# A change to a kernel

A Trainium2 kernel in raw Bass. Each change is traced through the code before it is run; then its result is given, and at the end why.

## The inputs

From the reference program:

~~~python
kernel_name = 'mk_cond_resid_d1_seqx_r2_4d1124'
_drawn_inputs = setup_inputs
def setup_inputs(seed: int=0):
    np.random.seed(seed)
    _w = jnp.asarray
    def _rec_inputs():
        import jax
        import jax.numpy as jnp
        _rk = jax.random.key(seed)
        x = 8.748e-05 + 1 * jax.random.normal(jax.random.fold_in(_rk, 1), (8, 512, 1024), jnp.float32)
        _lenS = 512 - jax.random.randint(jax.random.fold_in(_rk, 7), (8,), 0, max(1, 512 // 4) + 1, jnp.int32)
        _lenS2 = 512 - jax.random.randint(jax.random.fold_in(_rk, 8), (8,), 0, max(1, 512 // 4) + 1, jnp.int32)
        cond_2048 = -9.80646e-05 + 1.00041 * jax.random.normal(jax.random.fold_in(_rk, 11), (8, 1024), jnp.float32)
        return (x, cond_2048)
    x, cond_2048 = _rec_inputs()
    def _L0_cond_setup():
        import jax, jax.numpy as jnp
        import numpy as np
        DT = 0.01
        EPSILON = 0.08
        ALPHA = 0.7
        BETA = 0.8
        CLAMP = 20.0
        B, T, N = (128, 128, 1024)
        def _derivative(q, p, drive, coupling, bias):
            i_couple = jnp.tanh(q) @ coupling.T
            dq = q - q ** 3 / 3.0 - p + drive + i_couple + bias
            dp = EPSILON * (q + ALPHA - BETA * p)
            return (dq, dp)
        def _rk4_step(q, p, drive, coupling, bias):
            dq1, dp1 = _derivative(q, p, drive, coupling, bias)
            dq2, dp2 = _derivative(q + 0.5 * DT * dq1, p + 0.5 * DT * dp1, drive, coupling, bias)
            dq3, dp3 = _derivative(q + 0.5 * DT * dq2, p + 0.5 * DT * dp2, drive, coupling, bias)
            dq4, dp4 = _derivative(q + DT * dq3, p + DT * dp3, drive, coupling, bias)
            q_next = q + DT / 6.0 * (dq1 + 2 * dq2 + 2 * dq3 + dq4)
            p_next = p + DT / 6.0 * (dp1 + 2 * dp2 + 2 * dp3 + dp4)
            q_next = jnp.clip(q_next, -CLAMP, CLAMP)
            p_next = jnp.clip(p_next, -CLAMP, CLAMP)
            return (q_next, p_next)
        key = jax.random.key(seed)
        k1, k2, k3, k4 = jax.random.split(key, 4)
        return {'q0': jax.random.normal(k1, (B, N), dtype=jnp.float32), 'p0': jax.random.normal(k2, (B, N), dtype=jnp.float32), 'input_drive_seq': jax.random.normal(k3, (B, T, N), dtype=jnp.float32), 'coupling': jax.random.normal(k4, (N, N), dtype=jnp.float32) * 0.01, 'bias': jnp.zeros((N,), dtype=jnp.float32)}
    _L0_cond_all = _L0_cond_setup()
    _L0_cond_in = {k: v for k, v in _L0_cond_all.items() if k in ('coupling', 'bias')}
    del _L0_cond_all
    return {'x': x, 'cond_2048': cond_2048, 'L0_cond_coupling': _L0_cond_in['coupling'], 'L0_cond_bias': _L0_cond_in['bias']}
def setup_inputs(seed=0):
    import zlib
    import numpy as np
    out = dict(_drawn_inputs(seed))
    spreads = {'L0_cond_bias': (0.0, 0.1)}
    factors = {}
    for name, (base, spread) in spreads.items():
        noise = np.random.default_rng([zlib.crc32(name.encode()), seed]).standard_normal(out[name].shape)
        drawn = base * np.exp(spread * noise) if base else spread * noise
        out[name] = jnp.asarray(drawn.astype(out[name].dtype))
    for name, factor in factors.items():
        out[name] = (out[name] * factor).astype(out[name].dtype)
    return out
~~~

## The kernel

This version passes the check below. Lines that stand in the diff are not repeated here, as marked.

~~~python
from contextlib import ExitStack
import concourse.bass as bass
from concourse import mybir
F32 = mybir.dt.float32
BF16 = mybir.dt.bfloat16
ALU = mybir.AluOpType
ACT = mybir.ActivationFunctionType
AX_X = mybir.AxisListType.X
DT = 0.01
EPSILON = 0.08
ALPHA = 0.7
BETA = 0.8
CLAMP = 20.0
P = 128
PARTS = 3
STAGES = 4
AHEAD = [0.5 * DT, 0.5 * DT, DT, DT / 6.0]
# ... lines 18 to 25 stand in the diff
    HALF = 512
    assert P % B == 0 and T % STEPS == 0 and N % HALF == 0 and N == 2 * HALF
    x_rows = x.rearrange("b (k t) n -> k t b n", t=STEPS)
    out_rows = out.rearrange("b (k t) n -> k t b n", t=STEPS)
    def rows(tile):
        return tile[:, :]
    ctx = ExitStack()
    with ctx:
        def sbuf(name, shape, dtype=F32):
            return ctx.enter_context(nc.sbuf_tensor(name, shape, dtype))
        def psum(name, cols=HALF):
            return ctx.enter_context(nc.psum_tensor(name, [P, cols], F32))
        def sem(name):
            return ctx.enter_context(nc.semaphore(name))
        identity = sbuf("identity", [P, P])
        ones = sbuf("ones", [P, P])
        coupling_rows = sbuf("coupling_rows", [P, CH, N])
        cond_rows = sbuf("cond_rows", [B, N])
        bias_rows = sbuf("bias_rows", [CH, P])
        bias_col = sbuf("bias_col", [P, CH])
        whole = [sbuf(f"whole{i}", [P, HALF]) for i in range(2)]
        left = [sbuf(f"left{i}", [P, HALF]) for i in range(2)]
        weights = [sbuf(f"weights{k}", [P, CH, N], BF16) for k in range(PARTS)]
        act_words = sbuf("act_words", [P, CH, PARTS, B])
        act_parts = act_words[:, :, :, :].rearrange("p c k b -> p (c k b)").bitcast(BF16)
        Q = [sbuf(f"Q{s}", [P, CH, B]) for s in range(STAGES)]
        R = [sbuf(f"R{s}", [P, CH, B]) for s in range(STAGES)]
        drive_less_p = [sbuf(f"drive_less_p{s}", [P, CH, B]) for s in range(STAGES)]
        ahead = [sbuf(f"ahead{s}", [P, CH, B]) for s in range(STAGES)]
        current = [sbuf(f"current{s}", [P, CH, B]) for s in range(STAGES)]
# ... lines 56 to 63 stand in the diff
        dp_twice = sbuf("dp_twice", [P, CH, B])
        dp_most = sbuf("dp_most", [P, CH, B])
        dp_all = sbuf("dp_all", [P, CH, B])
        p_step = [sbuf(f"p_step{s}", [P, CH, B]) for s in range(STAGES)]
        p_unclipped = sbuf("p_unclipped", [P, CH, B])
        dq_part = [sbuf(f"dq_part{s}", [P, CH, B]) for s in range(STAGES - 1)]
        dq = [sbuf(f"dq{s}", [P, CH, B]) for s in range(STAGES - 1)]
        dq_mid = sbuf("dq_mid", [P, CH, B])
        dq_three = sbuf("dq_three", [P, CH, B])
        dq_most = sbuf("dq_most", [P, CH, B])
        x_in = [sbuf(f"x_in{i}", [P, N]) for i in range(2)]
# ... lines 75 to 97 stand in the diff
        dp_mid_ready, dp_twice_ready, dp_most_ready = sem("dp_mid_ready"), sem("dp_twice_ready"), sem("dp_most_ready")
        dp_all_ready, p_unclipped_ready = sem("dp_all_ready"), sem("p_unclipped_ready")
        dq_part_ready, dq_ready, dq_mid_ready = sem("dq_part_ready"), sem("dq_ready"), sem("dq_mid_ready")
        dq_three_ready, dq_most_ready = sem("dq_three_ready"), sem("dq_most_ready")
        block = ctx.enter_context(nc.Block())
        def for_blocks(eng, run):
            run(0, 0, True, False)
            run(1, 1, True, False)
            with eng.Fori(1, BLOCKS // 2 - 1) as pair:
                run(pair * 2, 0, True, True, pair)
                run(pair * 2 + 1, 1, True, True, pair)
            run(BLOCKS - 2, 0, True, True)
# ... lines 110 to 116 stand in the diff
        def _(eng):
            for c in range(CH):
                eng.dma_start(coupling_rows[:, c, :], coupling[c * P:(c + 1) * P, :]).then_inc(coupling_loaded, 16)
            eng.dma_start(cond_rows[:, :], cond).then_inc(small_loaded, 16)
            eng.dma_start(bias_rows[:, :], bias.rearrange("(c p) -> c p", p=P)).then_inc(small_loaded, 16)
            for k in range(2):
                eng.dma_start(rows(x_in[k]), x_rows[k]).then_inc(x_loaded[k], 16)
            def store(b, slot):
                eng.wait_ge(out_added, b * 2 + 3)
                eng.dma_start(out_rows[b], rows(x_out[slot])).then_inc(stored[slot], 16)
            def run(b, slot, has_next, has_done, pair=None):
                if pair is None:
                    pair = b // 2
                if has_done:
                    store(b - 2, slot)
                    eng.wait_ge(stored[slot], pair * 16)
                eng.dma_start(rows(x_out[slot]), x_rows[b]).then_inc(x_again[slot], 16)
                if not (isinstance(b, int) and b >= BLOCKS - 2):
                    eng.wait_ge(drive_turned, b + 1)
                    eng.dma_start(rows(x_in[slot]), x_rows[b + 2]).then_inc(x_loaded[slot], 16)
            for_blocks(eng, run)
            for slot in range(2):
                store(BLOCKS - 2 + slot, slot)
            for slot in range(2):
                eng.wait_ge(stored[slot], 16 * (BLOCKS // 2))
        @block.tensor
        def _(eng):
            def turn_drive(b, slot, pair):
                eng.wait_ge(x_loaded[slot], pair * 16 + 16)
                if not (isinstance(b, int) and b == 0):
                    eng.wait_ge(drive_ready, b * CH)
                for c in range(CH):
                    mm = eng.transpose(in_psum[c * P // HALF][:, c * P % HALF:c * P % HALF + P],
                                       x_in[slot][:, c * P:(c + 1) * P], identity[:, :])
                mm.then_inc(drive_turned, 1)
            def turn_trace(b, slot):
                eng.wait_ge(trace_done, (b + 1) * STEPS)
                eng.wait_ge(out_added, b * 2 + 1)
                for c in range(CH):
# ... lines 156 to 174 stand in the diff
                k, h = n // 2, n % 2
                if n >= 2:
                    eng.wait_ge(turned_copied, n - 1)
                for m in range(HALF // P):
                    mm = eng.transpose(in_psum[h][:, m * P:(m + 1) * P],
                                       coupling_rows[:, h * HALF // P + m, k * P:(k + 1) * P], identity[:, :])
                mm.then_inc(turned, 1)
            eng.wait_ge(small_loaded, 32)
            for c in range(CH):
                eng.transpose(out_psum[0][:, c * B:(c + 1) * B], cond_rows[:, c * P:(c + 1) * P],
                              identity[0:B, 0:B])
            eng.transpose(out_psum[1][:, 0:CH], bias_rows[:, :], identity[0:CH, 0:CH]).then_inc(start_turned, 1)
# ... lines 187 to 192 stand in the diff
                if has_next:
                    turn_drive(b + 1, 1 - slot, pair + slot)
                if has_done:
# ... lines 196 to 209 stand in the diff
        @block.scalar
        def _(eng):
            def take_drive(b, slot):
                eng.wait_ge(drive_turned, b + 1)
                for c in range(CH):
                    eng.activation(drive[slot][:, :, c, :],
                                   in_psum[c * P // HALF][:, c * P % HALF:c * P % HALF + P]
                                   .rearrange("p (t b) -> p t b", b=B),
                                   ACT.Identity, bias=bias_col[:, c:c + 1]).then_inc(drive_ready, 1)
            def tanh(g, q):
                a, z = GROUPS[g]
                eng.activation(act_words[:, a:z, 0, :], q[:, a:z, :], ACT.Tanh).then_inc(tanh_ready, 1)
            for n in range(2 * CH):
                eng.wait_ge(turned, n + 1)
# ... lines 224 to 231 stand in the diff
            def run(b, slot, has_next, has_done, pair=None):
                if has_next:
# ... lines 234 to 246 stand in the diff
        @block.gpsimd
        def _(eng):
            eng.memset(ones[:, :], 1.0).then_inc(ones_made, 1)
# ... lines 250 to 320 stand in the diff
            def split_rest(g, count):
                a, z = GROUPS[g]
                def halves(k):
                    return act_words[:, a:z, k, :].bitcast(BF16)[:, :, 1::2]
                eng.wait_ge(tanh_ready, count)
                eng.tensor_tensor(act_words[:, a:z, 1, :], act_words[:, a:z, 0, :], halves(0),
                                  ALU.subtract).then_inc(rest_ready, 1)
                eng.wait_ge(rest_ready, count)
                eng.tensor_tensor(act_words[:, a:z, 2, :], act_words[:, a:z, 1, :], halves(1),
                                  ALU.subtract).then_inc(parts_ready, 1)
            for n in range(2 * CH):
                k, h = n // 2, n % 2
                tile = (slice(None), k, slice(h * HALF, (h + 1) * HALF))
                eng.wait_ge(turned_copied, n + 1)
                eng.tensor_copy(weights[0][tile], upper(whole[h][:, :])).then_inc(weights_made, 1)
                eng.tensor_tensor(left[h][:, :], whole[h][:, :], upper(whole[h][:, :]),
                                  ALU.subtract).then_inc(left_made, 1)
                eng.wait_ge(left_made, n + 1)
                eng.tensor_copy(weights[1][tile], upper(left[h][:, :])).then_inc(weights_made, 1)
# ... lines 340 to 353 stand in the diff
                    pair = b // 2
                if has_done:
                    eng.wait_ge(x_again[slot], pair * 16)
                    eng.wait_ge(trace_turned, b - 1)
                    for h in range(2):
                        part = x_out[slot][:, h * HALF:(h + 1) * HALF]
# ... lines 360 to 414 stand in the diff
                eng.wait_ge(trace_turned, BLOCKS - 1 + slot)
                for h in range(2):
                    part = x_out[slot][:, h * HALF:(h + 1) * HALF]
                    eng.tensor_tensor(part, out_psum[h][:, :], part, ALU.add).then_inc(out_added, 1)
_INS = ["x", "cond_2048", "L0_cond_coupling", "L0_cond_bias"]
def kernel(**inputs):
    import numpy as np
    import concourse.bacc as bacc
    from concourse.bass_utils import run_bass_kernel_spmd
    nc = bacc.Bacc("TRN2", target_bir_lowering=False, num_devices=1)
    arrays = {f"in_{name}": np.ascontiguousarray(inputs[name]) for name in _INS}
    aps = [nc.dram_tensor(name, a.shape, mybir.dt.from_np(a.dtype), kind="ExternalInput").ap()
           for name, a in arrays.items()]
    out = nc.dram_tensor("out", inputs["x"].shape, F32, kind="ExternalOutput").ap()
    build(nc, *aps, out)
    return run_bass_kernel_spmd(nc, [arrays], core_ids=[0]).results[0]["out"]
~~~

## The check

Each version is built for the chip and then run in the instruction-level simulator with its race detector on. The run must end, and the outputs must be finite and agree with the reference within bounds. A version can fail by a data race, a semaphore race, a deadlock, NaN or inf, wrong values, a read of memory that it has not written, or a refusal by the build. The simulator fills memory that was never written with NaN and refuses most reads of bytes that still belong to an earlier tile.

## Change 1, to the kernel above

~~~diff
--- before.py
+++ after.py
@@ -18,8 +18,9 @@
 def build(nc: bass.Bass, x, cond, coupling, bias, out):
     B, T, N = x.shape
     CH = N // P
-    EARLY = 3
-    GROUPS = [(0, EARLY), (EARLY, CH)]
+    GROUPS = [(0, 3), (3, 5), (5, CH)]
+    G = len(GROUPS)
+    LANES = 32
     W = CH * B
     STEPS = P // B
     BLOCKS = T // STEPS
@@ -56,8 +57,11 @@
         square = [sbuf(f"square{s}", [P, CH, B]) for s in range(STAGES)]
         third = [sbuf(f"third{s}", [P, CH, B]) for s in range(STAGES)]
         cubic = [sbuf(f"cubic{s}", [P, CH, B]) for s in range(STAGES)]
+        known = [sbuf(f"known{s}", [P, CH, B]) for s in range(STAGES)]
         base = [sbuf(f"base{s}", [P, CH, B]) for s in range(STAGES)]
         unclipped = sbuf("unclipped", [P, CH, B])
+        v_turned = sbuf("v_turned", [P, CH, LANES])
+        v_current = sbuf("v_current", [P, CH, B])
         dp_part = [sbuf(f"dp_part{s}", [P, CH, B]) for s in range(STAGES)]
         dp = [sbuf(f"dp{s}", [P, CH, B]) for s in range(STAGES)]
         dp_mid = sbuf("dp_mid", [P, CH, B])
@@ -75,23 +79,26 @@
         x_out = [sbuf(f"x_out{i}", [P, N]) for i in range(2)]
         drive = [sbuf(f"drive{i}", [P, STEPS, CH, B]) for i in range(2)]
         trace = [sbuf(f"trace{i}", [P, CH, STEPS, B]) for i in range(2)]
-        u_psum = [psum("u_early"), psum("u_late")]
+        u_psum = [psum(f"u{g}") for g in range(G)]
+        v_psum = psum("v", CH * LANES)
         in_psum = [psum("in_low"), psum("in_high")]
         out_psum = [psum("out_low"), psum("out_high")]
         ones_made, identity_made = sem("ones_made"), sem("identity_made")
         coupling_loaded, small_loaded = sem("coupling_loaded"), sem("small_loaded")
         turned, turned_copied = sem("turned"), sem("turned_copied")
         left_made, weights_made = sem("left_made"), sem("weights_made")
-        start_turned, bias_ready = sem("start_turned"), sem("bias_ready")
+        start_turned, bias_ready, v_cleared = sem("start_turned"), sem("bias_ready"), sem("v_cleared")
         x_loaded = [sem(f"x_loaded{i}") for i in range(2)]
         x_again = [sem(f"x_again{i}") for i in range(2)]
         stored = [sem(f"stored{i}") for i in range(2)]
         drive_turned, drive_ready = sem("drive_turned"), sem("drive_ready")
         trace_done, trace_turned, out_added = sem("trace_done"), sem("trace_turned"), sem("out_added")
         u_ready, u_taken = sem("u_ready"), sem("u_taken")
+        v_ready, v_turned_ready, v_current_ready = sem("v_ready"), sem("v_turned_ready"), sem("v_current_ready")
         q_ready, q_unclipped = sem("q_ready"), sem("q_unclipped")
         tanh_ready, rest_ready, parts_ready = sem("tanh_ready"), sem("rest_ready"), sem("parts_ready")
         square_ready, third_ready, cubic_ready = sem("square_ready"), sem("third_ready"), sem("cubic_ready")
+        known_ready = sem("known_ready")
         ahead_ready, base_ready = sem("ahead_ready"), sem("base_ready")
         drive_less_p_ready, p_ready = sem("drive_less_p_ready"), sem("p_ready")
         dp_part_ready, dp_ready, p_step_ready = sem("dp_part_ready"), sem("dp_ready"), sem("p_step_ready")
@@ -110,7 +117,8 @@
             run(BLOCKS - 1, 1, False, True)
         def counts(eng, b, t, s):
             n = (b * STEPS + t) * STAGES + s
-            return [eng.snap(n * 2 + i) for i in range(1, 5)]
+            values = [eng.snap(n * G + i) for i in range(1, 2 * G + 1)]
+            return values[:G], values[G:]
         def upper(words):
             return words.bitcast(BF16)[:, 1::2]
         @block.sync
@@ -156,19 +164,30 @@
                     mm = eng.transpose(out_psum[c * P // HALF][:, c * P % HALF:c * P % HALF + P],
                                        trace[slot][:, c, :, :].rearrange("p t b -> p (t b)"), identity[:, :])
                 mm.then_inc(trace_turned, 1)
-            def products(targets, sources, first):
-                for m in targets:
-                    g = 0 if m < EARLY else 1
-                    at = (m - GROUPS[g][0]) * PARTS * B
-                    for k in sources:
-                        for w in range(PARTS):
-                            mm = eng.matmul(u_psum[g][:, at:at + PARTS * B],
-                                            weights[w][:, k, m * P:(m + 1) * P],
-                                            act_parts[:, k * 2 * PARTS * B + 1:(k + 1) * 2 * PARTS * B:2],
-                                            start=first and (m, k, w) == (targets[0], sources[0], 0),
-                                            stop=False, skip_group_check=True)
+            def products_by_targets(targets, sources):
+                (a, z), bank = GROUPS[targets], u_psum[targets]
+                for m in range(a, z):
+                    at = (m - a) * PARTS * B
+                    for g in sources:
+                        for k in range(*GROUPS[g]):
+                            for w in range(PARTS):
+                                mm = eng.matmul(bank[:, at:at + PARTS * B],
+                                                weights[w][:, k, m * P:(m + 1) * P], parts(k),
+                                                start=(m, g, k, w) == (a, 1, GROUPS[1][0], 0),
+                                                stop=False, skip_group_check=True)
                 return mm
-            early, late = range(EARLY), range(EARLY, CH)
+            def products_by_lanes(g):
+                a, z = GROUPS[g]
+                for k in range(a, z):
+                    for w in range(PARTS):
+                        targets = weights[w][:, k, :].rearrange("p (c j i) -> p c j i", j=P // LANES, i=LANES)
+                        for j in range(P // LANES):
+                            mm = eng.matmul(v_psum[j * LANES:j * LANES + PARTS * B, :], parts(k),
+                                            targets[:, :, j, :], start=(k, w) == (a, 0),
+                                            stop=(k, w) == (z - 1, PARTS - 1), tile_position=(0, j * LANES))
+                return mm
+            def parts(k):
+                return act_parts[:, k * 2 * PARTS * B + 1:(k + 1) * 2 * PARTS * B:2]
             eng.wait_ge(identity_made, 1)
             eng.wait_ge(coupling_loaded, 16 * CH)
             for n in range(2 * CH):
@@ -187,6 +206,7 @@
             eng.wait_ge(turned_copied, 2 * CH)
             turn_drive(0, 0, 0)
             eng.wait_ge(weights_made, 2 * CH * PARTS)
+            eng.wait_ge(v_cleared, 1)
             def run(b, slot, has_next, has_done, pair=None):
                 if pair is None:
                     pair = b // 2
@@ -196,14 +216,15 @@
                     turn_trace(b - 2, slot)
                 with eng.Fori(0, STEPS * STAGES) as s:
                     n = b * (STEPS * STAGES) + s
-                    c1, c2 = eng.snap(n * 2 + 1), eng.snap(n * 2 + 2)
-                    eng.wait_ge(parts_ready, c1)
-                    products(early, early, True)
-                    eng.wait_ge(u_taken, c1)
-                    products(late, early, True)
-                    eng.wait_ge(parts_ready, c2)
-                    products(early, late, False).then_inc(u_ready, 1)
-                    products(late, late, False).then_inc(u_ready, 1)
+                    c = [eng.snap(n * G + i) for i in range(1, G + 1)]
+                    eng.wait_ge(parts_ready, c[0])
+                    products_by_lanes(0).then_inc(v_ready, G)
+                    for g in range(1, G):
+                        eng.wait_ge(parts_ready, c[g])
+                        mm = products_by_targets(0, [g])
+                    mm.then_inc(u_ready, 1)
+                    for g in range(1, G):
+                        products_by_targets(g, range(1, G)).then_inc(u_ready, 1)
             for_blocks(eng, run)
             for slot in range(2):
                 turn_trace(BLOCKS - 2 + slot, slot)
@@ -224,8 +245,8 @@
                 if n >= 2:
                     eng.wait_ge(weights_made, PARTS * (n - 1))
                 eng.copy(whole[n % 2][:, :], in_psum[n % 2][:, :]).then_inc(turned_copied, 1)
-            eng.wait_ge(q_ready, 2)
-            for g in range(2):
+            eng.wait_ge(q_ready, G)
+            for g in range(G):
                 tanh(g, Q[0])
             eng.wait_ge(bias_ready, 1)
             take_drive(0, 0)
@@ -234,13 +255,12 @@
                     take_drive(b + 1, 1 - slot)
                 with eng.Fori(0, STEPS) as t:
                     for s in range(STAGES):
-                        c1, c2, c3, c4 = counts(eng, b, t, s)
-                        eng.wait_ge(q_ready, c2)
-                        eng.activation(square[s][:, :, :], Q[s][:, :, :], ACT.Square).then_inc(square_ready, 2)
-                        eng.wait_ge(q_ready, c3)
-                        tanh(0, Q[(s + 1) % STAGES])
-                        eng.wait_ge(q_ready, c4)
-                        tanh(1, Q[(s + 1) % STAGES])
+                        now, then = counts(eng, b, t, s)
+                        eng.wait_ge(q_ready, now[-1])
+                        eng.activation(square[s][:, :, :], Q[s][:, :, :], ACT.Square).then_inc(square_ready, G)
+                        for g in range(G):
+                            eng.wait_ge(q_ready, then[g])
+                            tanh(g, Q[(s + 1) % STAGES])
                     eng.copy(trace[slot][:, :, bass.ds(t, 1), :].rearrange("p c o b -> p (c o) b"),
                              Q[0][:, :, :]).then_inc(trace_done, 1)
             for_blocks(eng, run)
@@ -250,71 +270,73 @@
             eng.wait_ge(ones_made, 1)
             eng.affine_select(identity[:, :], ones[:, :], [[-1, P]], ALU.is_equal, 0.0, base=0,
                               channel_multiplier=1).then_inc(identity_made, 1)
-            eng.wait_ge(q_ready, 2)
-            eng.tensor_copy(R[0][:, :, :], Q[0][:, :, :]).then_inc(p_ready, 2)
+            eng.wait_ge(q_ready, G)
+            eng.tensor_copy(R[0][:, :, :], Q[0][:, :, :]).then_inc(p_ready, G)
             def run(b, slot, has_next, has_done, pair=None):
                 with eng.Fori(0, STEPS) as t:
                     drive_now = drive[slot][:, bass.ds(t, 1), :, :].rearrange("p o c b -> p (o c) b")
                     def less_p(s, count):
                         eng.wait_ge(p_ready, count)
                         eng.tensor_tensor(drive_less_p[s][:, :, :], drive_now, R[s][:, :, :],
-                                          ALU.subtract).then_inc(drive_less_p_ready, 2)
+                                          ALU.subtract).then_inc(drive_less_p_ready, G)
                     for s in range(STAGES):
-                        c1, c2, c3, c4 = counts(eng, b, t, s)
+                        if s > 0:
+                            before = now[-1]
+                        now, then = counts(eng, b, t, s)
                         if s == 0:
                             eng.wait_ge(drive_ready, b * CH + CH)
-                            less_p(0, c2)
+                            less_p(0, now[-1])
                         else:
-                            eng.wait_ge(u_taken, c1)
-                            eng.wait_ge(dq_part_ready, c2)
+                            eng.wait_ge(u_taken, before)
+                            eng.wait_ge(dq_part_ready, now[-1])
                             eng.tensor_tensor(dq[s - 1][:, :, :], dq_part[s - 1][:, :, :],
                                               current[s - 1][:, :, :], ALU.add)\
-                               .then_inc(dq_ready, 4 if s == 1 else 2)
+                               .then_inc(dq_ready, 2 * G if s == 1 else G)
                         if s == 3:
-                            eng.wait_ge(dq_ready, c2)
+                            eng.wait_ge(dq_ready, now[-1])
                             eng.tensor_tensor(dq_mid[:, :, :], dq[1][:, :, :], dq[2][:, :, :],
-                                              ALU.add).then_inc(dq_mid_ready, 8)
-                            eng.wait_ge(dp_twice_ready, c2)
+                                              ALU.add).then_inc(dq_mid_ready, STAGES * G)
+                            eng.wait_ge(dp_twice_ready, now[-1])
                             eng.tensor_tensor(dp_most[:, :, :], dp_twice[:, :, :], dp[0][:, :, :],
-                                              ALU.add).then_inc(dp_most_ready, 8)
-                        eng.wait_ge(p_ready, c2)
+                                              ALU.add).then_inc(dp_most_ready, STAGES * G)
+                        eng.wait_ge(p_ready, now[-1])
                         eng.tensor_scalar(dp_part[s][:, :, :], R[s][:, :, :], -BETA, ALPHA,
-                                          ALU.mult, ALU.add).then_inc(dp_part_ready, 2)
-                        eng.wait_ge(dp_part_ready, c2)
-                        eng.wait_ge(q_ready, c2)
+                                          ALU.mult, ALU.add).then_inc(dp_part_ready, G)
+                        eng.wait_ge(dp_part_ready, now[-1])
+                        eng.wait_ge(q_ready, now[-1])
                         eng.tensor_tensor(dp[s][:, :, :], dp_part[s][:, :, :], Q[s][:, :, :],
-                                          ALU.add).then_inc(dp_ready, 2)
-                        eng.wait_ge(dp_ready, c2)
+                                          ALU.add).then_inc(dp_ready, G)
+                        eng.wait_ge(dp_ready, now[-1])
                         if s < 3:
                             eng.tensor_scalar(p_step[s][:, :, :], dp[s][:, :, :], EPSILON * AHEAD[s], None,
-                                              ALU.mult).then_inc(p_step_ready, 2)
-                            eng.wait_ge(p_step_ready, c2)
+                                              ALU.mult).then_inc(p_step_ready, G)
+                            eng.wait_ge(p_step_ready, now[-1])
                             eng.tensor_tensor(R[s + 1][:, :, :], p_step[s][:, :, :], R[0][:, :, :],
-                                              ALU.add).then_inc(p_ready, 2)
-                            less_p(s + 1, c4)
-                            eng.wait_ge(cubic_ready, c2)
-                            eng.tensor_tensor(dq_part[s][:, :, :], cubic[s][:, :, :],
+                                              ALU.add).then_inc(p_ready, G)
+                            less_p(s + 1, then[-1])
+                            eng.wait_ge(known_ready, now[-1])
+                            eng.tensor_tensor(dq_part[s][:, :, :], known[s][:, :, :],
                                               drive_less_p[s][:, :, :], ALU.add)\
-                               .then_inc(dq_part_ready, 4 if s == 0 else 2)
+                               .then_inc(dq_part_ready, 2 * G if s == 0 else G)
                         if s == 2:
                             eng.tensor_tensor(dp_mid[:, :, :], dp[1][:, :, :], dp[2][:, :, :],
-                                              ALU.add).then_inc(dp_mid_ready, 8)
-                            eng.wait_ge(dp_mid_ready, c2)
+                                              ALU.add).then_inc(dp_mid_ready, STAGES * G)
+                            eng.wait_ge(dp_mid_ready, now[-1])
                             eng.tensor_scalar(dp_twice[:, :, :], dp_mid[:, :, :], 2.0, None,
-                                              ALU.mult).then_inc(dp_twice_ready, 8)
+                                              ALU.mult).then_inc(dp_twice_ready, STAGES * G)
                         if s == 3:
-                            eng.wait_ge(dp_most_ready, c2)
+                            eng.wait_ge(dp_most_ready, now[-1])
                             eng.tensor_tensor(dp_all[:, :, :], dp_most[:, :, :], dp[3][:, :, :],
-                                              ALU.add).then_inc(dp_all_ready, 8)
-                            eng.wait_ge(dp_all_ready, c2)
+                                              ALU.add).then_inc(dp_all_ready, STAGES * G)
+                            eng.wait_ge(dp_all_ready, now[-1])
                             eng.tensor_scalar(p_step[3][:, :, :], dp_all[:, :, :], EPSILON * AHEAD[3], None,
-                                              ALU.mult).then_inc(p_step_ready, 2)
-                            eng.wait_ge(p_step_ready, c2)
+                                              ALU.mult).then_inc(p_step_ready, G)
+                            eng.wait_ge(p_step_ready, now[-1])
                             eng.tensor_tensor(p_unclipped[:, :, :], p_step[3][:, :, :], R[0][:, :, :],
-                                              ALU.add).then_inc(p_unclipped_ready, 8)
-                            eng.wait_ge(p_unclipped_ready, c2)
+                                              ALU.add).then_inc(p_unclipped_ready, STAGES * G)
+                            eng.wait_ge(p_unclipped_ready, now[-1])
                             eng.tensor_scalar(R[0][:, :, :], p_unclipped[:, :, :], -CLAMP, CLAMP,
-                                              ALU.max, ALU.min).then_inc(p_ready, 2)
+                                              ALU.max, ALU.min).then_inc(p_ready, G)
             for_blocks(eng, run)
         @block.vector
         def _(eng):
@@ -340,14 +362,14 @@
                 eng.tensor_tensor(weights[2][tile], left[h][:, :], upper(left[h][:, :]),
                                   ALU.subtract).then_inc(weights_made, 1)
             eng.wait_ge(start_turned, 1)
+            eng.memset(v_psum[:, :], 0.0).then_inc(v_cleared, 1)
             for a, z in GROUPS:
                 eng.tensor_copy(Q[0][:, a:z, :], out_psum[0][:, a * B:z * B].rearrange("p (c b) -> p c b", b=B))\
                    .then_inc(q_ready, 1)
             eng.tensor_copy(bias_col[:, :], out_psum[1][:, 0:CH]).then_inc(bias_ready, 1)
             eng.wait_ge(bias_ready, 1)
-            eng.sem_inc(u_taken, 1)
             eng.sem_inc(out_added, 1)
-            for g in range(2):
+            for g in range(G):
                 split_rest(g, g + 1)
             def run(b, slot, has_next, has_done, pair=None):
                 if pair is None:
@@ -360,55 +382,67 @@
                         eng.tensor_tensor(part, out_psum[h][:, :], part, ALU.add).then_inc(out_added, 1)
                 with eng.Fori(0, STEPS) as t:
                     for s in range(STAGES):
-                        c1, c2, c3, c4 = counts(eng, b, t, s)
-                        eng.wait_ge(square_ready, c2)
+                        now, then = counts(eng, b, t, s)
+                        eng.wait_ge(square_ready, now[-1])
                         eng.scalar_tensor_tensor(third[s][:, :, :], square[s][:, :, :], -1.0 / 3.0, Q[s][:, :, :],
-                                                 ALU.mult, ALU.mult).then_inc(third_ready, 2)
+                                                 ALU.mult, ALU.mult).then_inc(third_ready, G)
                         if s < 3:
-                            eng.wait_ge(drive_less_p_ready, c2)
+                            eng.wait_ge(drive_less_p_ready, now[-1])
                             eng.scalar_tensor_tensor(ahead[s][:, :, :], drive_less_p[s][:, :, :], AHEAD[s],
-                                                     Q[0][:, :, :], ALU.mult, ALU.add).then_inc(ahead_ready, 2)
+                                                     Q[0][:, :, :], ALU.mult, ALU.add).then_inc(ahead_ready, G)
                         else:
-                            eng.wait_ge(dq_mid_ready, c2)
+                            eng.wait_ge(dq_mid_ready, now[-1])
                             eng.scalar_tensor_tensor(dq_three[:, :, :], dq_mid[:, :, :], 2.0, dq[0][:, :, :],
-                                                     ALU.mult, ALU.add).then_inc(dq_three_ready, 8)
-                        eng.wait_ge(third_ready, c2)
+                                                     ALU.mult, ALU.add).then_inc(dq_three_ready, STAGES * G)
+                        eng.wait_ge(third_ready, now[-1])
                         eng.tensor_tensor(cubic[s][:, :, :], third[s][:, :, :], Q[s][:, :, :],
-                                          ALU.add).then_inc(cubic_ready, 2)
+                                          ALU.add).then_inc(cubic_ready, G)
                         if s == 3:
-                            eng.wait_ge(drive_less_p_ready, c2)
-                            eng.wait_ge(dq_three_ready, c2)
+                            eng.wait_ge(drive_less_p_ready, now[-1])
+                            eng.wait_ge(dq_three_ready, now[-1])
                             eng.tensor_tensor(dq_most[:, :, :], dq_three[:, :, :], drive_less_p[3][:, :, :],
-                                              ALU.add).then_inc(dq_most_ready, 8)
-                            eng.wait_ge(dq_most_ready, c2)
+                                              ALU.add).then_inc(dq_most_ready, STAGES * G)
+                        eng.wait_ge(v_ready, now[-1])
+                        eng.transpose(v_turned[:, :, :].rearrange("p c r -> p (c r)"), v_psum[:, :])\
+                           .then_inc(v_turned_ready, G)
+                        if s == 3:
+                            eng.wait_ge(dq_most_ready, now[-1])
                             eng.scalar_tensor_tensor(ahead[3][:, :, :], dq_most[:, :, :], AHEAD[3],
-                                                     Q[0][:, :, :], ALU.mult, ALU.add).then_inc(ahead_ready, 2)
-                        eng.wait_ge(cubic_ready, c2)
-                        eng.wait_ge(ahead_ready, c2)
-                        eng.scalar_tensor_tensor(base[s][:, :, :], cubic[s][:, :, :], AHEAD[s], ahead[s][:, :, :],
-                                                 ALU.mult, ALU.add).then_inc(base_ready, 2)
-                        for g, ready, taken, split, in_step in ((0, c1, c2, c3, c1), (1, c2, c3, c4, c2)):
-                            a, z = GROUPS[g]
-                            eng.wait_ge(u_ready, ready)
+                                                     Q[0][:, :, :], ALU.mult, ALU.add).then_inc(ahead_ready, G)
+                        eng.wait_ge(v_turned_ready, now[-1])
+                        eng.tensor_reduce(v_current[:, :, :],
+                                          v_turned[:, :, 0:PARTS * B].rearrange("p c (k b) -> p c b k", k=PARTS),
+                                          AX_X, ALU.add).then_inc(v_current_ready, G)
+                        eng.wait_ge(cubic_ready, now[-1])
+                        eng.wait_ge(v_current_ready, now[-1])
+                        eng.tensor_tensor(known[s][:, :, :], cubic[s][:, :, :], v_current[:, :, :],
+                                          ALU.add).then_inc(known_ready, G)
+                        eng.wait_ge(known_ready, now[-1])
+                        eng.wait_ge(ahead_ready, now[-1])
+                        eng.scalar_tensor_tensor(base[s][:, :, :], known[s][:, :, :], AHEAD[s], ahead[s][:, :, :],
+                                                 ALU.mult, ALU.add).then_inc(base_ready, G)
+                        for g, (a, z) in enumerate(GROUPS):
+                            eng.wait_ge(u_ready, now[g])
                             eng.tensor_reduce(current[s][:, a:z, :],
                                               u_psum[g][:, 0:(z - a) * PARTS * B]
                                               .rearrange("p (c k b) -> p c b k", k=PARTS, b=B),
                                               AX_X, ALU.add).then_inc(u_taken, 1)
-                            eng.wait_ge(u_taken, taken)
+                            eng.wait_ge(u_taken, now[g])
                             if g == 0:
-                                eng.wait_ge(base_ready, c2)
+                                eng.wait_ge(base_ready, now[-1])
                             if s < 3:
                                 eng.scalar_tensor_tensor(Q[s + 1][:, a:z, :], current[s][:, a:z, :], AHEAD[s],
                                                          base[s][:, a:z, :], ALU.mult, ALU.add)\
                                    .then_inc(q_ready, 1)
                             else:
+                                first = g == 0
                                 eng.scalar_tensor_tensor(unclipped[:, a:z, :], current[s][:, a:z, :], AHEAD[s],
                                                          base[s][:, a:z, :], ALU.mult, ALU.add)\
-                                   .then_inc(q_unclipped, 7 if g == 0 else 1)
-                                eng.wait_ge(q_unclipped, in_step)
+                                   .then_inc(q_unclipped, (STAGES - 1) * G + 1 if first else 1)
+                                eng.wait_ge(q_unclipped, now[g])
                                 eng.tensor_scalar(Q[0][:, a:z, :], unclipped[:, a:z, :], -CLAMP, CLAMP,
                                                   ALU.max, ALU.min).then_inc(q_ready, 1)
-                            split_rest(g, split)
+                            split_rest(g, then[g])
             for_blocks(eng, run)
             for slot in range(2):
                 eng.wait_ge(x_again[slot], 16 * (BLOCKS // 2))
~~~

### Trace

1. The diff, hunk by hunk.
- Constants: `GROUPS = [(0, 3), (3, 5), (5, CH)]`, `G = 3`, `LANES = 32`.
- SBUF: new `known{s}`, `v_turned`, `v_current`.
- PSUM and semaphores: `u_psum` becomes three tensors, `v_psum` is new at 256 columns; new `v_cleared`, `v_ready`, `v_turned_ready`, `v_current_ready`, `known_ready`.
- `counts` returns `now` and `then`, three values each.
- Tensor: `products` splits into `products_by_targets` and `products_by_lanes`; the `u_taken` wait goes; `v_cleared` is awaited once.
- Scalar: one tanh per group, three per stage.
- GpSimd: increments scaled by `G`; `dq_part` reads `known` instead of `cubic`; `before` replaces `c1`.
- Vector: memset of `v_psum`, the initial `sem_inc(u_taken, 1)` removed, a transpose, a reduce, `known`, and three groups in the tail.

2. Sizes. B=8, N=1024, CH=8, STEPS=16, BLOCKS=32, PARTS*B=24. PSUM needs 7 tensors of 2 KiB plus 1 KiB, so 15 KiB of 16. Whether the allocator pads `v` to a bank is not printed; nothing is concluded from it. SBUF growth is small: `known` 4×256 B, `v_turned` 1 KiB, `v_current` 256 B per partition.

3. Are the lane products right? For k in 0..2, stationary `parts(k)` is [128, 24] at step 2, moving is `targets[:, :, j, :]`, [128, 8, 32], so 256 columns into `v_psum[32j:32j+24, :]`. Output starts at 0, 32, 64, 96 match `tile_position=(0, 32j)`. With (k,w)=(0,0), `start` fires once per j, and the Trainium skill (PSUM) puts a zero region at bank × written quadrants, so j=1 does not clear j=0. Sums over k and w accumulate. How the builder compares a two-dimensional output with the three-dimensional moving shape is not printed.

4. Does the Vector transpose restore the layout? Independent 32×32 blocks send `v_psum[32j+r, 32c+i]` to `v_turned[32j+i, c, r]`. Partition 32j+i is exactly the target index inside chunk c, and r = part*8 + b. The reduce takes r in 0..23. Rows 24..31 of each quadrant are read by the transpose; `eng.memset(v_psum[:, :], 0.0)` wrote them, and `eng.wait_ge(v_cleared, 1)` holds the matmuls behind it. No unwritten bytes.

5. Start flags of `products_by_targets`. Target group 0, sources [1]: start at (0,1,3,0), once. Sources [2]: g=2 never matches, so it adds. Targets m=1 and m=2 find cleared bits and overwrite first. Group 1 starts at (3,1,3,0), group 2 at (5,1,3,0). Sources 0..2 reach all eight targets through v, sources 3..7 through u. The sum is complete, and `known = cubic + v_current` carries v into both `base` and `dq_part`.

6. Semaphore counts for step t, stage s, n=4t+s. `now` is 3n+1..3n+3. Initial `q_ready` is 3, `parts_ready` 3, `p_ready` 3.
- `v_ready` after stage n is 3n+3, as awaited.
- `dq_part_ready`: 6, 9, 12 for s=0..2, awaited as 6, 9, 12 at s=1..3.
- `dq_ready` in a step: 6, 9, 12; the s=3 wait is 12.
- `q_unclipped`: 10, 11, 12 against `now[g]` = 10, 11, 12 at t=0; one step later 22, 23, 24.
- `dp_mid_ready`: 12 against a wait of 9 at s=2, with 0 beforehand.
- `u_taken` starts at 0 now; at s=1 `before` is 3, all three reduces of stage 0.
At t=15 of the last block the same arithmetic holds with n=2047: `now[-1]`=6144. No count is out of step and no cycle appears: v needs only `parts_ready` c[0].

7. With the `u_taken` wait gone from Tensor, can a bank be overwritten before its reduce? u0 of stage n+1 is written after `parts_ready` c[1], which comes from `split_rest(1, then[1])`, after Vector passed `wait_ge(u_taken, now[0])`. u1 and u2 are written after c[2], when all three reduces were awaited. v is written after c[0]; Vector had by then waited `v_turned_ready`. The banks are ordered.

8. Who still reads `act_words` when tanh overwrites it? Old code raised the first `u_ready` after every read of early sources, and the second after everything, so each tanh followed its readers. In the new code, stage n=0 on Tensor, in order:
- lanes(0) reads k=0..2;
- targets 0 reads k=3,4, then k=5..7, `u_ready`=1;
- targets 1 reads k=3..7, 2×5×3=30 matmuls, `u_ready`=2;
- targets 2 reads k=3..7, 3×5×3=45 matmuls, `u_ready`=3.

Group 0: Vector waits `u_ready` 1, writes `Q[1][:, 0:3]`, `q_ready`=4, then Scalar writes `act_words[:, 0:3, 0, :]`. All readers of k=0..2 came before `u_ready`=1, and the Trainium skill (TensorE) has matmuls completing in program order. That group is safe.

9. Group 1, same question. Vector waits `u_ready` 2, reduces u1, waits `u_taken` 2, writes `Q[1][:, 3:5]`, `q_ready`=5. Scalar passes `eng.wait_ge(q_ready, then[1])` (5) and runs `tanh(1, Q[1])`, writing `act_words[:, 3:5, 0, :]`. Tensor may still be in `products_by_targets(2, range(1, G))`, whose `for g in sources: for k in range(*GROUPS[g])` reads `parts(3)` and `parts(4)` again for m=5, 6 and 7.

Does anything else order them? `u_ready`=3 follows those 45 matmuls, but its only waiter is Vector at g=2, `eng.wait_ge(u_ready, now[2])`, which comes after `split_rest(1, then[1])`. Scalar waits only `q_ready`. `rest_ready`, `tanh_ready` and `parts_ready` involve no Tensor completion. So the tanh write of part 0, and the Vector writes of parts 1 and 2 in `split_rest(1, ...)`, have no order against the reads of stage 0 by target group 2. It recurs in every stage.

10. Can the delay on Vector be taken as an order? Group 0's reduce, update, tanh and split sit before group 1's reduce, so the collision may be narrow in time or the matmuls may finish first. That is timing, not a wait; the engines synchronize only through semaphores. The missing edge stays.

11. Remaining places, briefly. Group 2's tanh follows `u_ready`=3 and has no later reader in the stage. `ahead`, `dq_three` and `dq_most` keep their waits. `Q[0]` rewritten at s=3 for chunks 0..2 follows `base_ready`, which followed square, `third` and `cubic` of that stage. Vector reading PSUM as its only tensor input in the transpose is legal by access rules.

12. Weighing. Layout, start flags and counts agree with the intended sum. Build acceptance of the lane matmul and the PSUM-source transpose is the smaller uncertainty. The unordered pair in step 9 exists on every schedule from the first stage: Tensor reads of chunks 3 and 4 for target group 2 against Scalar's tanh of group 1. The forecast is that the race detector reports it; wrong values would only be a consequence of the same overlap.

Verdict before the run: it fails with a data race (chance of passing: 6 in 100).

### Result

The version failed with a data race.

~~~text
RaceCondition: Single-core race (core 0)
WRITE(act_words) without proper synchronization with prior op READ(act_words) which is PE instruction #233, but this WRITE is only synchronized with PE instructions through #200.
Prior Instruction I-422 :  PE Matmult out=[dt.float32@u2_set+48:[[512, 128], [1, 24]]] in=[dt.bfloat16@act_words_set+145:[[384, 128], [2, 24]], dt.bfloat16@weights2_set+3968:[[8192, 128], [1, 128]]] start_tensor_calc=False stop_tensor_calc=False tile_size=(128, 128) tile_position=(0, 0) 
Current Instruction I-1555 : ACT Activation wait:S[q_ready]>=R[Activation_tmp_1552] out=[dt.float32@act_words_set+72:[[192, 128], [24, 2], [1, 8]]] in=[dt.float32@Q1_set+24:[[64, 128], [1, 16]], 0, 1, 0] func=ActivationFunctionType.Tanh  update:S[tanh_ready]++1
  Fi
~~~

## Trying a fix

Step 9 found it. I-422 reads `act_parts` at 145, chunk 3, into `u2` at 48, target 7: matmul #233, the 33rd after #200, which ends target group 1. I-1555 is `tanh(1, Q[1])`, writing `act_words` from 72. The message breaks off after that.

~~~diff
--- before.py
+++ after.py
@@ -225,5 +225,7 @@
                     mm.then_inc(u_ready, 1)
                     for g in range(1, G):
-                        products_by_targets(g, range(1, G)).then_inc(u_ready, 1)
+                        products_by_targets(g, [1])
+                    for g in range(1, G):
+                        products_by_targets(g, range(2, G)).then_inc(u_ready, 1)
             for_blocks(eng, run)
             for slot in range(2):
~~~

Both later target groups now read chunks 3 and 4 before the second `u_ready`, so `tanh(1, ...)` and `split_rest(1, ...)` follow every reader. Each bank still starts once, at source group 1, and adds source group 2; the 75 matmuls and three increments are unchanged. Bank reuse still waits for `c[2]`. The remaining risk is a fault later in the run, in code the failed run never reached, or a numerical bound. Chance of passing: 88 in 100.

The patched version passed the check.

The patched version passed in the simulator and was not run on a chip. By the code, the second `u_ready` now follows every read of chunks 3 and 4, and the race detector no longer reports the pair, so the patch cures the fault. It gives up the overlap of 18 matmuls of target group 2 with Vector's work on group 1. A Scalar wait for `u_ready` at `now[2]` before `tanh(1, ...)` would be another place, untested.

## Why change 1 failed

The increment that lets an input be overwritten has to follow the last matmul that reads it. The rule comes from the message and from the Trainium skill's architecture overview, by which engines synchronize only through semaphores. Before the change, `products(early, late, False)` raised the first `u_ready`, and `products(late, late, False)`, the last call to read the late sources, raised the second. A chip is exposed to the same overwrite.

The trace in hindsight. The forecast was right, by the right cause. Steps 8 and 9 decided it, and both hold: they set Tensor's issue order against the `u_ready` counts. The message confirms the tanh against such a read. The Vector writes in `split_rest(1, ...)`, also named in step 9, are not in the message; they follow the tanh, and the patched version orders them behind the same reads. Step 12's doubt over build acceptance is settled for the build in the check, since the failing version ran and the patched version keeps the lane matmul and the Vector transpose. Whether the allocator pads `v` to a bank, left open in step 2, stays open: both versions were built, but PSUM would hold the tensors either way.

To carry over. When outputs are split into more groups and each group's completion lets its input chunks be overwritten, list every later matmul that still reads those chunks. The increment that the overwrite waits for must follow the last such read, not just the group's own output.
